# A change to a kernel

A Trainium2 kernel in raw Bass. Each change is traced through the code before it is run; then its result is given, and at the end why.

## The inputs

From the reference program:

~~~python
kernel_name = 'mk_early_fusion_d1_tok_img256_r4_9ddec7'
~~~

The reference program's inputs, by name, type and shape:

~~~text
x: float32 [8, 3, 64, 64]
txt: float32 [8, 77, 64]
L0_tok_ln1_g: float32 [192]
L0_tok_ln1_b: float32 [192]
L0_tok_W1: float32 [192, 64]
L0_tok_b1: float32 [64]
L0_tok_ln2_g: float32 [64]
L0_tok_ln2_b: float32 [64]
L0_tok_Wp1: float32 [64, 64]
L0_tok_bp1: float32 [64]
L0_tok_lnp_g: float32 [64]
L0_tok_lnp_b: float32 [64]
L0_tok_Wp2: float32 [64, 64]
L0_tok_bp2: float32 [64]
L0_attn_x_mix: float32 [6, 64]
L0_attn_W_r: float32 [64, 64]
L0_attn_W_k: float32 [64, 64]
L0_attn_W_v: float32 [64, 64]
L0_attn_W_o: float32 [64, 64]
L0_attn_A_w: float32 [64, 64]
L0_attn_B_w: float32 [64, 64]
L0_attn_b_w: float32 [64]
L0_attn_A_a: float32 [64, 64]
L0_attn_B_a: float32 [64, 64]
L0_attn_b_a: float32 [64]
L0_attn_A_g: float32 [64, 128]
L0_attn_B_g: float32 [128, 64]
L0_attn_k_k: float32 [64]
L0_attn_k_a: float32 [64]
L0_attn_r_k: float32 [64]
L0_attn_gn_w: float32 [64]
L0_attn_gn_b: float32 [64]
L0_ffn_Wg: float32 [64, 8]
L0_ffn_bg: float32 [8]
L0_ffn_bias: float32 [8]
L0_ffn_W1: float32 [8, 64, 128]
L0_ffn_b1: float32 [8, 128]
L0_ffn_W2: float32 [8, 128, 64]
L0_ffn_b2: float32 [8, 64]
~~~

## The kernel

This version passes the check below. Parts that the changes do not touch are left out, as marked.

~~~python
from contextlib import ExitStack
import numpy as np
import concourse.bass as bass
from concourse import mybir
F32 = mybir.dt.float32
F32R = mybir.dt.float32r
ALU = mybir.AluOpType
ACT = mybir.ActivationFunctionType
AX = mybir.AxisListType
P = 128
D = 64
BATCH = 8
# ... lines 13 to 23 left out
NU = 1 + NIMG + NTXT
# ... lines 25 to 40 left out
CONST, NCONST = columns(("ident", P), ("masks", 2 * P), ("suffix", P), ("m1", P),
                        *((f"m{l}", P) for l in LEVELS), ("seq", J), ("block", J * D),
                        ("tri", E * E), ("fold", D))
# ... lines 44 to 52 left out
def constants():
# ... lines 54 to 58 left out
    t[:, CONST["ident"]] = np.eye(P)
    t[:, CONST["masks"]] = np.concatenate([su, iu], 1)
# ... lines 61 to 72 left out
    t[:, CONST["fold"]] = np.tile(np.eye(D), (2, 1))
# ... lines 74 to 79 left out
def build(nc, patches, text, consts, pick, rows, cols, tokw, attw, w1, w2, out):
    ctx = ExitStack()
    with ctx:
# ... lines 83 to 102 left out
        ident = const("ident")
# ... lines 104 to 139 left out
        RR = two("RR", [P, G, D])
# ... lines 141 to 143 left out
        MM = SQ
# ... lines 145 to 148 left out
        LVHA = [two(f"LVHA{i}_", [P, 2, G, D]) for i in range(2)]
        HAT = two("HAT", [P, 3, G, D])
        BP = [two(f"BP{i}_", [P, G, D]) for i in range(2)]
        KP = two("KP", [P, G, D])
        FAB = [two(f"FAB{i}_", [P, 4, P]) for i in range(2)]
# ... lines 154 to 159 left out
        EJ = [two(f"EJ{i}_", [P, J]) for i in range(2)]
# ... lines 161 to 200 left out
        PS = ctx.enter_context(nc.psum_tensor("PS", [P, 8, 512], F32))
        def sems(names):
            return [sem(n) for n in names.split()]
        l_patch, l_text, l_ident, l_const, l_pick, l_rows, l_cols, l_tokw, l_attw, l_w1, l_w2 = sems(
            "l_patch l_text l_ident l_const l_pick l_rows l_cols l_tokw l_attw l_w1 l_w2")
# ... lines 206 to 217 left out
        (lvov_ready, lv_ready, uw_ready, uwc_ready, vb_ready, ub_ready, de_ready, fold_ready, hov_ready, hoc_ready,
         t_ready,
         lrb_ready, bpb_ready, bp_ready, rr_ready, k2_ready, gb_ready, blocks, dve1, pool1) = sems(
             "lvov_ready lv_ready uw_ready uwc_ready vb_ready ub_ready de_ready fold_ready hov_ready hoc_ready "
             "t_ready "
             "lrb_ready bpb_ready bp_ready rr_ready k2_ready gb_ready blocks dve1 pool1")
        y_ready, ysb_ready, pp_ready, pu_ready, qq_ready, q_ready = (
            sems(f"{n}0 {n}1") for n in ("y_ready", "ysb_ready", "pp_ready", "pu_ready", "qq_ready", "q_ready"))
        s_ready, ops_ready, sps_ready, oo_ready = sems("s_ready ops_ready sps_ready oo_ready")
        (mv2_ready, rs2_ready, og_ready, ogt_ready, ogtc_ready, att_ready, mv3_ready, rs3_ready, xn_ready,
         x1_ready, rank_ready, xr_ready, xd_ready, x2t_ready, xhl_ready, lg_ready, ls_ready, pex_ready,
         cf_ready, cr_ready, cp_ready, ct_ready, ctc_ready) = sems(
             "mv2_ready rs2_ready og_ready ogt_ready ogtc_ready att_ready mv3_ready rs3_ready xn_ready "
             "x1_ready rank_ready xr_ready xd_ready x2t_ready xhl_ready lg_ready ls_ready pex_ready "
             "cf_ready cr_ready cp_ready ct_ready ctc_ready")
        z_ready, c_ready, relu_done, hc_done, y_done, y_sum, ys_ready, fin_ready, fin_done, stored = sems(
            "z_ready c_ready relu_done hc_done y_done y_sum ys_ready fin_ready fin_done stored")
        dve2, pool2 = sems("dve2 pool2")
        block = ctx.enter_context(nc.Block())
        class Chain:
            def __init__(self, eng, s):
                self.eng, self.s, self.n = eng, s, 0
            def mark(self, ins):
                self.n += 1
                ins.then_inc(self.s, 1)
                return self.n
            def wait(self, n):
                self.eng.wait_ge(self.s, n)
            def link(self, ins):
                self.wait(self.mark(ins))
        SLOT = [0, 1, 2, 1, 2, 1] + list(range(NU - NTXT, NU))
        HQ = [2 * (k % NIMG) for k in range(3 * NIMG)] + [2 * NIMG + 2 * t for t in range(NTXT)]
        def skip(*_):
            pass
        def level(r, li, levels):
            return r * levels + li + 1
        SLOTS = ((NU - 2, NU - 1), (0, 1), (2, 3))
        def bank(s, i):
            return PS[:, 3 * s + i, :]
        def wide(r, s):
            return PS[:, 6 + s, :] if r else bank(s, 1)
        DONE = {u: 2 * r + s + 1 for r, us in enumerate(SLOTS) for s, u in enumerate(us)}
        LAST = NU - 1
        STEPS = NCH - 1
        def without(u, r, s):
            return 2 * r + s + 1 - (2 * r + s + 1 >= DONE[u])
        IMAGE, TEXT = range(4), range(4, 10)
# ... lines 265 to 478 stand in the diff
        @block.sync
        def _(sp):
            sp.dma_start(PT[:, :, :], patches).then_inc(l_patch, 16)
            sp.dma_start(KC[:, 0:P], consts[:, 0:P]).then_inc(l_ident, 16)
            sp.dma_start(KC[:, P:], consts[:, P:]).then_inc(l_const, 16)
            sp.dma_start(AW[:, :], attw).then_inc(l_attw, 16)
            sp.dma_start(W1raw, w1).then_inc(l_w1, 16)
            sp.dma_start(W2[:, :], w2).then_inc(l_w2, 16)
            width = HALF * D
            for u in range(2 * GROUPS):
                sp.wait_ge(fin_done, u + 1)
                sp.dma_start(out[:, u * width:(u + 1) * width],
                             H1[:, u * HALF:(u + 1) * HALF, :].rearrange("p q d -> p (q d)")).then_inc(stored, 16)
            sp.wait_ge(stored, 16 * 2 * GROUPS)
        @block.gpsimd
        def _(pool):
            c0 = Chain(pool, pool0)
            c0.link(nc.gpsimd.memset(half[:, :], -0.5))
            c0.link(nc.gpsimd.memset(XT[D:P, 0, :, :, 0:1], 0.0))
            for s in range(2):
                c0.link(nc.gpsimd.memset(TH[s][D:P, :], 0.0))
                last = nc.gpsimd.memset(TH[s][D:D + 1, :], 1.0)
                if s == 0:
                    c0.link(last)
            last.then_inc(memsets, 1)
            pool.wait_ge(memsets, 1)
            def rsqrt0(i, tiles):
                t = slice(tiles.start, tiles.stop)
                pool.wait_ge(var_ready, i + 1)
                c0.link(nc.gpsimd.tensor_scalar(rs0[:, t, :], mv0[:, t, 1:2], EPS, None, ALU.add))
                nc.gpsimd.tensor_tensor(rs0[:, t, :], rs0[:, t, :], half[:, 0:len(tiles)].unsqueeze(2), ALU.pow)\
                    .then_inc(rs_ready, 1)
            def patch():
                rsqrt0(0, IMAGE)
            def texts():
                rsqrt0(1, TEXT)
            def factors():
                nc.gpsimd.memset(PK[:, :].bitcast(F32), 0.0)
                for s in range(2):
                    last = nc.gpsimd.memset(CT[s][:, :].bitcast(F32), 0.0)
                last.then_inc(zeros, 1)
                pool.wait_ge(w_rounded, 1)
                nc.gpsimd.tensor_tensor(W1l[:, :], W1raw, W1h[:, :].bitcast(F32), ALU.subtract).then_inc(w_rest, 1)
# ... lines 522 to 537 left out
            def image(i):
                if i % 2 == 0:
                    rsqrt0(2 + i // 2, IMAGE)
# ... lines 541 to 544 left out
            def proj(r, s):
                pool.wait_ge(sgt_ready, 2 * r + (s + 1))
                nc.gpsimd.tensor_scalar(SG[s][:, :], SG[s][:, :], 0.5, 0.5, ALU.mult, ALU.add)\
                    .then_inc(sg_ready, 1)
            def lora(r, s):
                pool.wait_ge(ss_ready, 2 * r + (s + 1))
                c1.link(nc.gpsimd.tensor_scalar(RN[s][:, :, :], SS[s][:, :, :], 1e-24, None, ALU.max))
                nc.gpsimd.tensor_tensor(RN[s][:, :, :], RN[s][:, :, :], half[:, 0:G].unsqueeze(2), ALU.pow)\
                    .then_inc(rn_ready, 1)
                pool.wait_ge(rk_ready, 2 * r + (s + 1))
                pool.wait_ge(l_rows, 16)
                nc.gpsimd.tensor_tensor(RR[s][:, :, :], RK[s][:, :, 0, :], row("r_k"), ALU.mult)\
                    .then_inc(rr_ready, 1)
            def cum(r, s):
                pool.wait_ge(l_const, 16)
                pool.wait_ge(rk_ready, 2 * r + (s + 1))
                for g in range(G):
                    last = block(VB[s][:, g, :, :], RK[s][:, g, 2:3, :])
                last.then_inc(vb_ready, 1)
            def gates(r, s):
# ... lines 565 to 575 left out
            def fuse(r, s):
                u = SLOTS[r][s]
                if u not in (0, LAST):
                    pool.wait_ge(qq_ready[s], level(r, 3, 4))
                    nc.gpsimd.tensor_tensor(DE[s], const("fold").unsqueeze(1).to_broadcast([P, J, D]),
# ... lines 581 to 587 left out
                pool.wait_ge(hoc_ready, 2 * r + (s + 1))
# ... lines 589 to 605 left out
            def stats(i):
                pool.wait_ge(mv2_ready, i + 1)
                rsqrt(mv2, ve2, rs2, GN_EPS, rs2_ready)
            def att(i):
                pool.wait_ge(mv3_ready, i + 1)
                rsqrt(mv3, ve3, rs3, EPS, rs3_ready)
            run(patch=patch, texts=texts, factors=factors, image=image, proj=proj, lora=lora, cum=cum, gates=gates,
                fuse=fuse, stats=stats, att=att)
        @block.scalar
        def _(act):
# ... lines 616 to 638 left out
            def image(i):
# ... lines 640 to 651 left out
            def proj(r, s):
# ... lines 653 to 661 left out
            def lora(r, s):
                act.wait_ge(za_ready, 2 * r + (s + 1))
                nc.scalar.activation(TA[s][:, :, :], ZA[s][:, :, :], ACT.Tanh, scale=0.5).then_inc(ta_ready, 1)
                act.wait_ge(wg_ready, 2 * r + (s + 1))
                nc.scalar.activation(TWd[s][:, :, :], wide(r, s)[:, 0:2 * G * D].rearrange(
                    "p (g w d) -> p g w d", g=G, w=2)[:, :, 0, :], ACT.Tanh, scale=0.5).then_inc(tw_ready, 1)
            def cum(r, s):
                act.wait_ge(cum_ready, 2 * r + (s + 1))
                if r:
                    act.wait_ge(kp_ready, 2 * (r - 1) + (s + 1))
                nc.scalar.activation(EX[s][:, :, :, :].rearrange("p w g d -> p (w g d)"),
                                     bank(s, 0)[:, 0:3 * P], ACT.Exp)
                nc.scalar.activation(EJ[r % 2][s][:, :], bank(s, 0)[:, 3 * P:3 * P + J], ACT.Exp)
                nc.scalar.activation(NN[s][:, :, :].rearrange("p g d -> p (g d)"), bank(s, 0)[:, 0:P],
                                     ACT.Exp, scale=-1.0).then_inc(ex_ready, 1)
            def hats(r, s):
                act.wait_ge(ft_ready, 2 * r + (s + 1))
                copy(FAB[r % 2][s][:, :, :].rearrange("p w t -> p (w t)"), bank(s, 0)).then_inc(ftc_ready, 1)
            def turn(r, s):
                act.wait_ge(p1t_ready, 2 * r + (s + 1))
                copy(PI[s][:, :, :].rearrange("p g t -> p (g t)"), bank(s, 0)[:, 0:G * P]).then_inc(p1_ready, 1)
            def tlt(r, li, s):
                if li < 3:
                    act.wait_ge(pp_ready[s], level(r, li, 3))
                    copy(PI[s][:, :, :].rearrange("p g t -> p (g t)"), bank(s, 2)[:, 0:G * P])\
                        .then_inc(pu_ready[s], 1)
                act.wait_ge(qq_ready[s], level(r, li, 4))
                copy(QT[s][:, :, :].rearrange("p g t -> p (g t)"), bank(s, 1)[:, 0:G * P]).then_inc(q_ready[s], 1)
            def apply(r, s):
                act.wait_ge(lvov_ready, 2 * r + (s + 1))
                copy(ARCH[:, SLOTS[r][s], ARC["OV"].start:ARC["H"].stop], bank(s, 1)[:, P:4 * P])
                copy(LVHA[r % 2][s][:, 0, :, :], pairs(bank(s, 1)[:, 0:P])).then_inc(lv_ready, 1)
            def out(r, s):
                act.wait_ge(uw_ready, 2 * r + (s + 1))
                copy(UW[s].rearrange("p g w d -> p (g w d)"), bank(s, 2)[:, 0:2 * P]).then_inc(uwc_ready, 1)
            def fuse(r, s):
                act.wait_ge(fold_ready, 2 * r + (s + 1))
                if r:
                    act.wait_ge(hov_ready, 2 * (r - 1) + (s + 1))
                kept = P if SLOTS[r][s] == LAST else P + BLK
                copy(HO[s][:, 0:kept], bank(s, 2)[:, 0:kept]).then_inc(hoc_ready, 1)
            def heads(i):
                act.wait_ge(ogt_ready, i + 1)
                copy(OGT[:, :, :].rearrange("p c t -> p (c t)"), PS[:, OUT_BANK[i], 0:T * P]).then_inc(ogtc_ready, 1)
            def split(i):
                act.wait_ge(xn_ready, i + 1)
                copy(XD[:, :, 0, :], XN[:, :, :]).then_inc(xr_ready, 1)
            def feat(i, h):
                act.wait_ge(x2t_ready, 2 * i + h + 1)
                copy(XHL[i][:, h * HALF:(h + 1) * HALF, :].rearrange("p q t -> p (q t)"),
                     PS[:, FFN_BANK[i], 0:HALF * P])\
                    .then_inc(xhl_ready, 1)
            def rank(i):
                act.wait_ge(ls_ready, i + 1)
                nc.scalar.activation(PX[:, :, :], LS[:, :, :], ACT.Exp).then_inc(pex_ready, 1)
            def parts(i):
                act.wait_ge(cf_ready, i + 1)
                copy(CP[:, :, 0, :].bitcast(F32R), CF[:, i * Q:(i + 1) * Q, :]).then_inc(cr_ready, 1)
            def weights(i, h):
                act.wait_ge(ct_ready, 2 * i + h + 1)
                copy(CT[i % 2][0:2 * E, h * HALF * P:(h + 1) * HALF * P], PS[0:2 * E, FFN_BANK[i], 0:HALF * P])\
                    .then_inc(ctc_ready, 1)
            def front(u, h):
                for e in range(4 * h, 4 * h + 4):
                    x = E * u + e
                    act.wait_ge(z_ready, x + 1)
                    if x >= 2:
                        act.wait_ge(hc_done, x - 1)
                    nc.scalar.activation(RL[x % 2][:, :], PS[:, Z_BANK[x % 2], 0:HALF * P], ACT.Relu,
                                         bias=CL[:, COLS["b1e"]][:, e:e + 1]).then_inc(relu_done, 1)
            def back(u, h):
                if h == 0:
                    return
                act.wait_ge(y_sum, u + 1)
                if u:
                    act.wait_ge(fin_ready, u)
                copy(YS[:, :], PS[:, Y_BANK, 0:HALF * P]).then_inc(ys_ready, 1)
            run(texts=texts, factors=factors, image=image, proj=proj, lora=lora, cum=cum, hats=hats, turn=turn,
                apply=apply, tlt=tlt, out=out, fuse=fuse, heads=heads, split=split, feat=feat, rank=rank, parts=parts, weights=weights,
                front=front, back=back)
        @block.vector
        def _(dve):
            V = nc.vector
            TT, TS, STT = V.tensor_tensor, V.tensor_scalar, V.scalar_tensor_tensor
# ... lines 746 to 808 left out
            def image(i):
# ... lines 810 to 840 left out
            def proj(r, s):
                dve.wait_ge(rk_ready, 2 * r + (s + 1))
                TT(ZA[s][:, :, :], RK[s][:, :, 3, :], row("b_a"), ALU.add).then_inc(za_ready, 1)
                kk[s] = c1.mark(TT(KK[s][:, :, :], RK[s][:, :, 1, :], row("k_k"), ALU.mult))
                c1.wait(kk[s])
                c1.link(TT(SQ[s][:, :, :], KK[s][:, :, :], KK[s][:, :, :], ALU.mult))
                V.tensor_reduce(SS[s][:, :, :], SQ[s][:, :, :], AX.X, ALU.add).then_inc(ss_ready, 1)
            def lora(r, s):
                dve.wait_ge(tw_ready, 2 * r + (s + 1))
                TS(LW[s][:, :, :], TWd[s][:, :, :], DECAY / 2, DECAY / 2, ALU.mult, ALU.add).then_inc(w_ready, 1)
            def cum(r, s):
# ... lines 852 to 863 left out
                mm = c1.mark(TT(MM[s][:, :, :], RR[s][:, :, :], K2[s][:, :, :], ALU.mult))
                c1.wait(kn[s])
                b2[s] = c1.mark(STT(B2[s][:, :, :], TA[s][:, :, :], 1.0, KN[s][:, :, :], ALU.add, ALU.mult))
                c1.wait(mm)
                bon[s] = c1.mark(V.tensor_reduce(BON[s][:, :, :], MM[s][:, :, :], AX.X, ALU.add))
            def hats(r, s):
# ... lines 870 to 880 left out
            def gates(r, s):
                kept = ARCH[:, SLOTS[r][s]:SLOTS[r][s] + 1, :]
# ... lines 883 to 893 left out
            def products(r, s):
                dve.wait_ge(l_const, 16)
                dve.wait_ge(l_ident, 16)
                masks = const("masks")
                for g in range(G):
                    dve.wait_ge(l_ready, 4 * r + (2 * s + g + 1))
                    last = TT(AT[s][:, g, :], bank(s, 2 - g)[:, 0:P], masks[:, 0:P], ALU.mult)
                c1.link(last)
                c1.link(TT(AT[s][:, :, :], AT[s][:, :, :], twice(ident), ALU.add))
                TT(QT[s][:, :, :], AT[s][:, :, :], twice(const("m1")), ALU.mult).then_inc(q_ready[s], 1)
            def keep(r, s):
                masks = const("masks")
                if r:
                    dve.wait_ge(fold_ready, 2 * (r - 1) + (s + 1))
                for g in range(G):
                    L = bank(s, 2 - g)
                    TT(LKT[s][:, g, :, :].rearrange("p w t -> p (w t)"), L[:, 2 * P:4 * P], masks, ALU.mult)
                    last = TT(BL[s][:, g, BLK:], L[:, P:2 * P], masks[:, P:2 * P], ALU.mult)
                last.then_inc(lrb_ready, 1)
            def lt(r, li, s):
                dve.wait_ge(y_ready[s], level(r, li, 4))
                TT(YI[s][:, :, :], pairs(bank(s, 2)[:, 0:G * P]), twice(const(f"m{LEVELS[li]}")), ALU.mult)\
                    .then_inc(ysb_ready[s], 1)
            m = Chain(dve, dve2)
            def fuse(r, s):
                u = SLOTS[r][s]
# ... lines 920 to 942 left out
            def read(k):
                dve.wait_ge(hov_ready, DONE[SLOT[k]])
                dve.wait_ge(ops_ready, k)
                TT(OO[:, G * k:G * (k + 1), :], pairs(PS[:, SCAN_BANK[1], 0:P]),
                   pairs(ARCH[:, SLOT[k], ARC["OV"]]), ALU.add).then_inc(oo_ready, 1)
# ... lines 948 to 956 left out
            def stats(i):
                dve.wait_ge(hov_ready, DONE[0])
                dve.wait_ge(oo_ready, (i + 1) * T - 1)
                variances_of(lambda q: OO[:, i * Q + q, :], st2, mv2, mv2_ready)
            def centre(i):
                dve.wait_ge(mv2_ready, i + 1)
                for q in range(Q):
                    last = STT(X1[:, q, :], OO[:, i * Q + q, :], mv2[:, q, 0:1], arch(i, q, "GW"),
                               ALU.subtract, ALU.mult)
                last.then_inc(x1_ready, 1)
            def heads(i):
                dve.wait_ge(x1_ready, i + 1)
                dve.wait_ge(rs2_ready, i + 1)
                for q in range(Q):
                    last = STT(OG[:, q, :], X1[:, q, :], rs2[:, q, :], arch(i, q, "GB"), ALU.mult, ALU.add)
                last.then_inc(og_ready, 1)
            def att(i):
                dve.wait_ge(att_ready, i + 1)
                for c in range(T):
                    h = HQ[i * T + c]
                    last = TT(H1[:, i * Q + G * c:i * Q + G * (c + 1), :], HT[:, h:h + G, :],
                              pairs(PS[:, OUT_BANK[i], c * P:(c + 1) * P]), ALU.add)
                m.link(last)
                variances_of(lambda q: H1[:, i * Q + q, :], st3, mv3, mv3_ready)
            def split(i):
                dve.wait_ge(mv3_ready, i + 1)
                m.link(TT(XN[:, :, :], H1[:, i * Q:(i + 1) * Q, :], mv3[:, :, 0:1].to_broadcast([P, Q, D]),
                          ALU.subtract))
                dve.wait_ge(rs3_ready, i + 1)
                TT(XN[:, :, :], XN[:, :, :], rs3[:, :, :].to_broadcast([P, Q, D]), ALU.mult).then_inc(xn_ready, 1)
            def rest(i):
                dve.wait_ge(xn_ready, i + 1)
                dve.wait_ge(xr_ready, i + 1)
                TT(XD[:, :, 1, :], XN[:, :, :], XD[:, :, 0, :].bitcast(F32), ALU.subtract).then_inc(xd_ready, 1)
            def per_tile(ap):
                return ap.to_broadcast([P, Q, E])
            def rank(i):
# ... lines 994 to 1009 left out
            def choose(i):
# ... lines 1011 to 1016 left out
            def parts(i):
# ... lines 1018 to 1021 left out
            def front(u, h):
# ... lines 1023 to 1030 left out
            def fold(u):
                dve.wait_ge(fin_ready, u + 1)
                h = H1[:, u * HALF:(u + 1) * HALF, :]
                TT(h, h, PS[:, FIN_BANK, 0:HALF * D].rearrange("p (q d) -> p q d", q=HALF), ALU.add)\
                    .then_inc(fin_done, 1)
            run(patch=patch, texts=texts, factors=factors, image=image, proj=proj, lora=lora, cum=cum, hats=hats,
                gates=gates, products=products, keep=keep, lt=lt, fuse=fuse, step=step, read=read,
                stats=stats, centre=centre, heads=heads, att=att, split=split, rest=rest, rank=rank, choose=choose,
                parts=parts, front=front, fold=fold)
        @block.tensor
        def _(pe):
            mm = nc.tensor.matmul
            def transpose(dst, src):
                return nc.tensor.transpose(dst, src, ident)
            def patch():
                pe.wait_ge(l_ident, 16)
                pe.wait_ge(xh_ready, 1)
                for h in range(2):
                    for q in range(4):
                        last = transpose(PS[0:PH, 6 + h, q * P:(q + 1) * P], xh0[:, q, h * PH:(h + 1) * PH])
                last.then_inc(tr_ready, 1)
            def doubled(dst, q):
                return transpose(dst, XHD[:, q, :, :].rearrange("p w d -> p (w d)"))
            def texts():
                pe.wait_ge(xhd_ready, 1)
                for i, q in enumerate(TEXT):
                    last = doubled(PS[:, i // 4, (i % 4) * P:(i % 4 + 1) * P], q)
                last.then_inc(xtr_ready, 1)
                pe.wait_ge(l_attw, 16)
                mm(PS[:, 2, 0:D], AW[0:D, ATTW["A_aT"]], AW[0:D, ATTW["B_a"]], start=True, stop=True)\
                    .then_inc(aab_ready, 1)
            def image(i):
                if i == 0:
                    pe.wait_ge(l_tokw, 16)
                    pe.wait_ge(nt_ready, 1)
                    for q in IMAGE:
                        for h in range(2):
                            last = mm(PS[:, 6, q * D:(q + 1) * D], xT0[0:PH, h, q * P:(q + 1) * P],
                                      TW[0:PH, TOKW["W1"]][:, h * D:(h + 1) * D], start=h == 0, stop=h == 1)
                    last.then_inc(mm_ready, 1)
                if i in (2, 4):
                    pe.wait_ge(nt_ready, i // 2 + 1)
                    for c in range(2):
                        last = mm(PS[:, 6, c * P:(c + 1) * P], nT0[:, c, :], TW[:, TOKW[("Wp1", "Wp2")[i // 2 - 1]]],
                                  start=True, stop=True)
                    last.then_inc(mm_ready, 1)
                if i in (1, 3):
                    pe.wait_ge(xh_ready, i // 2 + 2)
                    for c in range(2):
                        last = transpose(PS[:, 7, c * P:(c + 1) * P],
                                         n0[:, 2 * c:2 * c + 2, :].rearrange("p g d -> p (g d)"))
                    last.then_inc(tr_ready, 1)
                if i == 5:
                    pe.wait_ge(xh_ready, 4)
                    for q in IMAGE:
                        last = doubled(PS[:, 7, q * P:(q + 1) * P], q)
                    last.then_inc(tr_ready, 1)
# ... lines 1088 to 1093 stand in the diff
                    pe.wait_ge(memsets, 1)
                if r < 2:
                    pe.wait_ge(xt_dve, r + 1)
                    pe.wait_ge(xt_act, r + 1)
                if r:
                    pe.wait_ge(p1_ready, 2 * (r - 1) + (s + 1))
                    pe.wait_ge(gb_ready, 2 * (r - 1) + (s + 1))
                x = XT[:, SLOTS[r][s], :, :, :].rearrange("p g j c -> p (g j c)")
                for g in range(G):
                    last = mm(bank(s, 0)[:, g * 4 * D:(g + 1) * 4 * D], tile(x, g), Wproj[:, :],
                              start=True, stop=True)
                last.then_inc(proj_ready, 1)
                mm(wide(r, s)[0:D, 0:G * P], Wlora[:, 0:D], x, start=True, stop=True)
                mm(wide(r, s)[:, G * P:2 * G * P], Wlora[:, D:D + P], x, start=True, stop=True)\
                    .then_inc(hid_ready, 1)
            def lora(r, s):
                pe.wait_ge(th_ready, 2 * r + (s + 1))
                pe.wait_ge(sg_ready, 2 * r + (s + 1))
                for g in range(G):
                    o = wide(r, s)[:, g * 2 * D:(g + 1) * 2 * D]
                    mm(o[:, 0:D], tile(TH[s], g), AW[:, ATTW["B_w"]], start=True, stop=True)
                    last = mm(o[:, D:2 * D], tile(SG[s], g), AW[:, ATTW["B_g"]], start=True, stop=True)
                last.then_inc(wg_ready, 1)
            def cum(r, s):
                pe.wait_ge(l_const, 16)
                pe.wait_ge(w_ready, 2 * r + (s + 1))
                lw = LW[s][:, :, :].rearrange("p g d -> p (g d)")
                for i, m in enumerate((masks[:, P:2 * P], masks[:, 0:P], const("suffix"))):
                    mm(bank(s, 0)[:, i * P:(i + 1) * P], m, lw, start=True, stop=True)
                for g in range(G):
                    last = mm(bank(s, 0)[g * D:(g + 1) * D, 3 * P:3 * P + J], LW[s][:, g, :], const("seq"),
                              start=True, stop=True)
                last.then_inc(cum_ready, 1)
            def hats(r, s):
                pe.wait_ge(hat_ready, 2 * r + (s + 1))
                for w, hat in enumerate((LVHA[r % 2][s][:, 1, :, :], *(HAT[s][:, w, :, :] for w in range(3)))):
                    last = transpose(bank(s, 0)[:, w * P:(w + 1) * P], hat.rearrange("p g d -> p (g d)"))
                last.then_inc(ft_ready, 1)
            def products(r, s):
                pe.wait_ge(ftc_ready, 2 * r + (s + 1))
                if r:
                    pe.wait_ge(q_ready[s], level(r - 1, 4, 5))
                    pe.wait_ge(t_ready, without(0, r - 1, s))
                    pe.wait_ge(hoc_ready, 2 * (r - 1) + (s + 1))
                if r == 0:
                    pe.wait_ge(gb_ready, 2 * r + (s + 1))
                for w in range(2):
                    for g in range(G):
                        rows_g = slice(g * D, (g + 1) * D)
                        last = mm(bank(s, 2 - g)[:, 2 * w * P:2 * (w + 1) * P], FAB[r % 2][s][rows_g, 2 + w, :],
# ... lines 1144 to 1146 left out
            def turn(r, s):
                pe.wait_ge(q_ready[s], level(r, 0, 5))
                pe.wait_ge(ftc_ready, 2 * r + (s + 1))
                for g in range(G):
                    last = transpose(bank(s, 0)[:, g * P:(g + 1) * P], QT[s][:, g, :])
                last.then_inc(p1t_ready, 1)
            def apply(r, s):
# ... lines 1154 to 1156 left out
                for g in range(G):
                    mm(bank(s, 1)[:, g * D:(g + 1) * D], LKT[s][:, g, 0, :], RK[s][:, g, 2, :],
                       start=True, stop=True)
                    mm(bank(s, 1)[:, P + g * D:P + (g + 1) * D], LKT[s][:, g, 1, :], RK[s][:, g, 2, :],
                       start=True, stop=True)
                    last = mm(bank(s, 1)[g * D:(g + 1) * D, 2 * P:4 * P], KP[s][:, g, :],
                              VB[s][:, g, :, :].rearrange("p j d -> p (j d)"), start=True, stop=True)
                last.then_inc(lvov_ready, 1)
            def lt(r, li, s):
# ... lines 1166 to 1170 left out
                for g in range(G):
                    last = mm(bank(s, 2)[:, g * P:(g + 1) * P], AT[s][:, g, :], PI[s][:, g, :],
                              start=True, stop=True)
                last.then_inc(y_ready[s], 1)
            def tlt(r, li, s):
# ... lines 1176 to 1179 left out
                if li < 3:
                    for g in range(G):
                        last = mm(bank(s, 2)[:, g * P:(g + 1) * P], QT[s][:, g, :], YI[s][:, g, :],
                                  start=True, stop=True)
                    last.then_inc(pp_ready[s], 1)
                for g in range(G):
                    last = mm(bank(s, 1)[:, g * P:(g + 1) * P], YI[s][:, g, :], QT[s][:, g, :],
                              start=True, stop=True)
                last.then_inc(qq_ready[s], 1)
            def out(r, s):
                pe.wait_ge(lv_ready, 2 * r + (s + 1))
                pe.wait_ge(q_ready[s], level(r, 4, 5))
                for g in range(G):
                    last = mm(bank(s, 2)[:, g * P:(g + 1) * P], QT[s][:, g, :],
                              LVHA[r % 2][s][:, :, g, :], start=True, stop=True)
                last.then_inc(uw_ready, 1)
            def fuse(r, s):
                u = SLOTS[r][s]
# ... lines 1198 to 1200 left out
                if u:
                    for g in range(G):
                        mm(bank(s, 1)[g * D:(g + 1) * D, first:BLK + P], UW[s][:, g, 1, :], BL[s][:, g, first:],
                           start=True, stop=True)
                if u != LAST:
                    pe.wait_ge(ub_ready, without(LAST, r, s))
                    for g in range(G):
                        mm(bank(s, 2)[g * D:(g + 1) * D, P:P + BLK], BP[r % 2][s][:, g, :],
                           UB[s][:, g, :, :].rearrange("p j d -> p (j d)"), start=True, stop=True)
                for g in range(G):
                    last = mm(bank(s, 2)[:, g * D:(g + 1) * D], BL[s][:, g, BLK:], UW[s][:, g, 0, :],
# ... lines 1212 to 1215 left out
            def step(k):
# ... lines 1217 to 1224 left out
                for j in range(J):
                    last = mm(PS[:, SCAN_BANK[0], j * D:(j + 1) * D], t[:, j * P:(j + 1) * P],
                              state(k)[:, j * D:(j + 1) * D], start=True, stop=True)
                last.then_inc(sps_ready, 1)
            def read(k):
# ... lines 1230 to 1238 left out
                for g in range(G):
                    for j in range(J):
                        last = mm(PS[j * C:(j + 1) * C, SCAN_BANK[1], g * D:(g + 1) * D],
# ... lines 1242 to 1244 left out
            def heads(i):
                if i == 0:
                    pe.wait_ge(hoc_ready, NU)
# ... lines 1248 to 1253 left out
            def att(i):
                pe.wait_ge(ogtc_ready, i + 1)
                for c in range(T):
                    last = mm(PS[:, OUT_BANK[i], c * P:(c + 1) * P], OGT[:, c, :], AW[:, ATTW["W_o"]],
                              start=True, stop=True)
                last.then_inc(att_ready, 1)
            def feat(i, h):
# ... lines 1261 to 1269 left out
            def rank(i):
                pe.wait_ge(hi_ready, 1)
                pe.wait_ge(lo_ready, 1)
                pe.wait_ge(xhl_ready, 2 * i + 2)
                for q in range(Q):
                    last = mm(PS[:, FFN_BANK[i], q * 2 * E:(q + 1) * 2 * E], XHL[i][:, q, :], WgH[:, :],
                              start=True, stop=True)
                last.then_inc(lg_ready, 1)
            def weights(i, h):
# ... lines 1279 to 1288 left out
            def front(u, h):
                if u == 0 and h == 0:
                    pe.wait_ge(w_rounded, 1)
                    pe.wait_ge(w_rest, 1)
                    pe.wait_ge(pick_ready, 1)
                    pe.wait_ge(zeros, 1)
                if h == 0:
                    pe.wait_ge(xhl_ready, u + 1)
                    pe.wait_ge(ctc_ready, u + 1)
                half = slice(u % 2 * HALF, (u % 2 + 1) * HALF)
                xhl = XHL[u // 2][:, half, :].rearrange("p q t -> p (q t)")
                for pair in (0, 2):
                    for e in (4 * h + pair, 4 * h + pair + 1):
                        x = E * u + e
                        if x >= 2:
                            pe.wait_ge(relu_done, x - 1)
                        z = PS[:, Z_BANK[x % 2], 0:HALF * P]
                        mm(z, W1h[:, e * EH:(e + 1) * EH], xhl, start=True, stop=False)
                        mm(z, W1l[:, e * EH:(e + 1) * EH], xhl, start=False, stop=True).then_inc(z_ready, 1)
                    for e in (4 * h + pair, 4 * h + pair + 1):
                        x = E * u + e
                        if x >= 2:
                            pe.wait_ge(hc_done, x - 1)
                        mm(PS[:, C_BANK[x % 2], 0:HALF * P], PK[:, e * P:(e + 1) * P], gates_of(u),
                           start=True, stop=True).then_inc(c_ready, 1)
            def back(u, h):
                if h == 0:
                    if u == 0:
                        pe.wait_ge(l_w2, 16)
                        pe.wait_ge(mv3_ready, 2)
                    else:
                        pe.wait_ge(ys_ready, u)
                for e in range(4 * h, 4 * h + 4):
                    pe.wait_ge(hc_done, E * u + e + 1)
                    mm(PS[(e % 2) * D:(e % 2 + 1) * D, Y_BANK, 0:HALF * P], W2[:, e * D:(e + 1) * D],
                       HC[e], start=e < 2, stop=False).then_inc(y_done, 1)
                if h:
                    mm(PS[:, Y_BANK, 0:HALF * P], PK[:, E * P:(E + 1) * P], gates_of(u), start=False, stop=True)                        .then_inc(y_sum, 1)
            def fold(u):
                pe.wait_ge(ys_ready, u + 1)
                if u:
                    pe.wait_ge(fin_done, u)
                for t in range(HALF):
                    last = mm(PS[:, FIN_BANK, t * D:(t + 1) * D], YS[:, t * P:(t + 1) * P], const("fold"),
                              start=True, stop=True)
# ... lines 1334 to 1340 stand in the diff
    from concourse import mybir as _mybir
    from concourse.bass_utils import run_bass_kernel_spmd as _run
    w = {name.replace("L0_", ""): _np.asarray(a) for name, a in inputs.items()}
    def packed(height, layout, width, **parts):
        t = _np.zeros((height, width), _np.float32)
        for name, a in parts.items():
            t[:a.shape[0], layout[name]] = a
        return t
    def twice(a):
        return _np.concatenate([a, a], 0)
    def diagonal(a):
        t = _np.zeros((2, D, 2, D), _np.float32)
        t[0, :, 0] = t[1, :, 1] = a
        return t.reshape(P, P)
    side = IMG // 8
    patches = w["x"].reshape(BATCH, 3, side, 8, side, 8).transpose(0, 2, 4, 3, 5, 1).reshape(BATCH, IMG, PATCH)
    patches = patches.reshape(G, J, NIMG, C, PATCH).transpose(1, 3, 2, 0, 4).reshape(P, NIMG * G, PATCH)
    text = _np.zeros((BATCH, NTXT * C, D), _np.float32)
    text[:, :TXT] = w["txt"]
    text = text.reshape(G, J, NTXT, C, D).transpose(1, 3, 2, 0, 4).reshape(P, NTXT * G, D)
    rows = packed(1, ROWS, NROWS, b1=w["tok_b1"][None], bp1=w["tok_bp1"][None], bp2=w["tok_bp2"][None],
                  k_k=w["attn_k_k"][None], k_a=w["attn_k_a"][None], r_k=w["attn_r_k"][None],
                  gn_w=w["attn_gn_w"][None], gn_b=w["attn_gn_b"][None], b_a=w["attn_b_a"][None],
                  bg=w["ffn_bg"][None], bias=w["ffn_bias"][None])
    cols = packed(P, COLS, NCOLS, ln1_g=w["tok_ln1_g"].reshape(2, PH).T, ln1_b=w["tok_ln1_b"].reshape(2, PH).T,
                  ln2_g=twice(w["tok_ln2_g"][:, None]), ln2_b=twice(w["tok_ln2_b"][:, None]),
                  lnp_g=twice(w["tok_lnp_g"][:, None]), lnp_b=twice(w["tok_lnp_b"][:, None]),
                  mix=twice(w["attn_x_mix"].T), b1e=w["ffn_b1"].T)
    tokw = packed(P, TOKW, NTOKW, W1=w["tok_W1"].reshape(2, PH, D).transpose(1, 0, 2).reshape(PH, 2 * D),
                  Wp1=diagonal(w["tok_Wp1"]), Wp2=diagonal(w["tok_Wp2"]))
    b2 = _np.zeros((2, E, P), _np.float32)
    b2[:, :, :D] = w["ffn_b2"]
    attw = packed(P, ATTW, NATTW, rkv=twice(_np.concatenate([w["attn_W_r"], w["attn_W_k"], w["attn_W_v"]], 1)),
                  A_w=twice(w["attn_A_w"]), A_g=twice(w["attn_A_g"]),
                  A_aT=_np.concatenate([w["attn_A_a"].T] * 2, 1), B_a=w["attn_B_a"],
                  B_w=_np.concatenate([w["attn_B_w"], w["attn_b_w"][None]], 0), B_g=w["attn_B_g"],
                  W_o=diagonal(w["attn_W_o"]), Wg=twice(w["ffn_Wg"]), b2=b2.reshape(2 * E, P))
    w1 = twice(w["ffn_W1"].transpose(1, 0, 2).reshape(D, E * EH))
    w2 = w["ffn_W2"].transpose(1, 0, 2).reshape(EH, E * D)
    nc = _bacc.Bacc("TRN2", target_bir_lowering=False, num_devices=1)
    arrays, args = {}, []
    for name, a in (("patches", patches), ("text", text), ("consts", constants()), ("pick", picks()),
                    ("rows", rows), ("cols", cols), ("tokw", tokw), ("attw", attw), ("w1", w1), ("w2", w2)):
# ... lines 1384 to 1391 left out
~~~

## The check

Each version is built for the chip and then run in the instruction-level simulator with its race detector on. The run must end, and the outputs must be finite and agree with the reference within bounds. A version can fail by a data race, a semaphore race, a deadlock, NaN or inf, wrong values, a read of memory that it has not written, or a refusal by the build. The simulator fills memory that was never written with NaN and refuses most reads of bytes that still belong to an earlier tile.

## Change 1, to the kernel above

~~~diff
--- before.py
+++ after.py
@@ -265,214 +265,228 @@
         SCAN_BANK, Z_BANK, C_BANK, Y_BANK, FIN_BANK = (6, 7), (3, 4), (5, 0), 1, 2
         OUT_BANK = (2, 1, 7)
         FFN_BANK = (2, 6, 7)
+        WARM_BANK = 5
         def run(patch=skip, texts=skip, factors=skip, image=skip, proj=skip, lora=skip, cum=skip, hats=skip,
                 gates=skip, products=skip, keep=skip, turn=skip, apply=skip, lt=skip, tlt=skip, out=skip, fuse=skip,
                 step=skip, read=skip, stats=skip, centre=skip, heads=skip, att=skip, split=skip, rest=skip,
-                feat=skip, rank=skip, choose=skip, parts=skip, weights=skip, front=skip, back=skip, fold=skip):
+                feat=skip, rank=skip, choose=skip, parts=skip, weights=skip, front=skip, back=skip, fold=skip, warm=skip):
             patch()
             texts()
             factors()
+            proj(0, 0)
+            proj(0, 1)
             image(0)
-            proj(0, 0)
+            lora(0, 0)
+            warm(6)
             image(1)
-            proj(0, 1)
-            lora(0, 0)
+            cum(0, 0)
+            warm(1)
+            image(2)
             lora(0, 1)
-            cum(0, 0)
+            warm(2)
+            hats(0, 0)
+            warm(3)
+            gates(0, 0)
+            image(3)
+            products(0, 0)
+            warm(1)
             cum(0, 1)
-            image(2)
-            hats(0, 0)
-            gates(0, 0)
+            warm(4)
             hats(0, 1)
-            image(3)
             gates(0, 1)
-            products(0, 0)
+            keep(0, 0)
+            image(4)
+            turn(0, 0)
             products(0, 1)
-            turn(0, 0)
-            keep(0, 0)
             keep(0, 1)
-            turn(0, 1)
-            image(4)
             apply(0, 0)
             lt(0, 0, 0)
-            lt(0, 0, 1)
+            turn(0, 1)
             apply(0, 1)
             image(5)
             tlt(0, 0, 0)
+            lt(0, 0, 1)
+            proj(1, 0)
+            lt(0, 1, 0)
+            proj(1, 1)
             tlt(0, 0, 1)
-            lt(0, 1, 0)
+            tlt(0, 1, 0)
             lt(0, 1, 1)
-            tlt(0, 1, 0)
+            lt(0, 2, 0)
+            lora(1, 0)
             tlt(0, 1, 1)
-            proj(1, 0)
-            lt(0, 2, 0)
-            proj(1, 1)
+            lora(1, 1)
+            tlt(0, 2, 0)
             lt(0, 2, 1)
-            tlt(0, 2, 0)
-            lora(1, 0)
+            cum(1, 0)
+            cum(1, 1)
             tlt(0, 2, 1)
-            cum(1, 0)
-            lora(1, 1)
             lt(0, 3, 0)
             lt(0, 3, 1)
-            cum(1, 1)
             tlt(0, 3, 1)
             tlt(0, 3, 0)
+            hats(1, 0)
             out(0, 0)
-            hats(1, 0)
             out(0, 1)
             hats(1, 1)
             fuse(0, 0)
             fuse(0, 1)
             products(1, 0)
+            keep(1, 0)
             products(1, 1)
             turn(1, 0)
-            keep(1, 0)
             gates(1, 0)
+            lt(1, 0, 0)
             keep(1, 1)
+            gates(1, 1)
+            apply(1, 0)
+            proj(2, 0)
+            tlt(1, 0, 0)
             turn(1, 1)
-            apply(1, 0)
-            gates(1, 1)
-            proj(2, 0)
             apply(1, 1)
-            lt(1, 0, 0)
+            lt(1, 0, 1)
+            lt(1, 1, 0)
+            lora(2, 0)
+            tlt(1, 0, 1)
             proj(2, 1)
-            lt(1, 0, 1)
-            tlt(1, 0, 0)
-            tlt(1, 0, 1)
-            lt(1, 1, 0)
             lt(1, 1, 1)
-            lora(2, 0)
             tlt(1, 1, 0)
             tlt(1, 1, 1)
+            lt(1, 2, 0)
             cum(2, 0)
+            lt(1, 2, 1)
+            tlt(1, 2, 0)
             lora(2, 1)
-            lt(1, 2, 0)
-            lt(1, 2, 1)
+            lt(1, 3, 0)
+            tlt(1, 2, 1)
+            tlt(1, 3, 0)
+            out(1, 0)
             cum(2, 1)
-            tlt(1, 2, 0)
-            tlt(1, 2, 1)
-            lt(1, 3, 0)
+            hats(2, 0)
             lt(1, 3, 1)
-            tlt(1, 3, 0)
+            fuse(1, 0)
             tlt(1, 3, 1)
-            out(1, 0)
-            hats(2, 0)
+            hats(2, 1)
+            products(2, 0)
             out(1, 1)
-            hats(2, 1)
-            fuse(1, 0)
+            keep(2, 0)
+            turn(2, 0)
+            fuse(1, 1)
+            lt(2, 0, 0)
             gates(2, 0)
-            fuse(1, 1)
+            products(2, 1)
+            keep(2, 1)
             gates(2, 1)
-            products(2, 0)
-            products(2, 1)
-            turn(2, 0)
+            apply(2, 0)
             turn(2, 1)
-            keep(2, 0)
-            keep(2, 1)
-            apply(2, 0)
-            lt(2, 0, 0)
+            tlt(2, 0, 0)
             apply(2, 1)
             lt(2, 0, 1)
-            tlt(2, 0, 0)
+            lt(2, 1, 0)
+            tlt(2, 0, 1)
+            tlt(2, 1, 0)
+            lt(2, 1, 1)
+            lt(2, 2, 0)
+            tlt(2, 1, 1)
+            tlt(2, 2, 0)
+            lt(2, 2, 1)
+            lt(2, 3, 0)
+            tlt(2, 2, 1)
+            tlt(2, 3, 0)
+            out(2, 0)
             step(1)
-            tlt(2, 0, 1)
-            lt(2, 1, 0)
             read(1)
-            lt(2, 1, 1)
-            tlt(2, 1, 0)
-            tlt(2, 1, 1)
-            lt(2, 2, 0)
-            lt(2, 2, 1)
-            tlt(2, 2, 0)
-            tlt(2, 2, 1)
-            lt(2, 3, 0)
-            tlt(2, 3, 0)
+            fuse(2, 0)
             lt(2, 3, 1)
-            out(2, 0)
-            tlt(2, 3, 1)
-            out(2, 1)
-            fuse(2, 0)
             step(2)
             read(2)
+            tlt(2, 3, 1)
             stats(0)
             step(3)
             centre(0)
-            fuse(2, 1)
             read(3)
             step(4)
-            heads(0)
+            out(2, 1)
             read(4)
             step(5)
+            fuse(2, 1)
+            read(5)
+            warm(5)
+            heads(0)
+            stats(1)
+            warm(1)
             att(0)
-            read(5)
             step(6)
-            stats(1)
+            read(6)
+            warm(1)
             split(0)
-            read(6)
+            rest(0)
             centre(1)
-            rest(0)
+            read(7)
             step(7)
+            warm(2)
             feat(0, 0)
-            read(7)
             feat(0, 1)
+            warm(1)
             heads(1)
             rank(0)
-            read(8)
+            warm(1)
+            att(1)
+            warm(10)
             choose(0)
-            att(1)
-            split(1)
             parts(0)
             weights(0, 0)
+            split(1)
+            read(8)
+            rest(1)
             stats(2)
-            rest(1)
-            centre(2)
             front(0, 0)
             feat(1, 0)
+            weights(0, 1)
+            centre(2)
+            front(0, 1)
             feat(1, 1)
+            back(0, 0)
             heads(2)
-            front(0, 1)
+            rank(1)
+            back(0, 1)
+            front(1, 0)
             att(2)
-            rank(1)
-            back(0, 0)
+            fold(0)
+            front(1, 1)
+            back(1, 0)
+            split(2)
             choose(1)
-            weights(0, 1)
-            front(1, 0)
             parts(1)
-            back(0, 1)
-            split(2)
+            back(1, 1)
             rest(2)
             weights(1, 0)
             feat(2, 0)
-            front(1, 1)
-            fold(0)
-            feat(2, 1)
-            back(1, 0)
+            fold(1)
             weights(1, 1)
             front(2, 0)
+            feat(2, 1)
+            front(2, 1)
             rank(2)
-            back(1, 1)
-            front(2, 1)
-            fold(1)
+            back(2, 0)
             choose(2)
-            back(2, 0)
+            back(2, 1)
             front(3, 0)
             parts(2)
-            back(2, 1)
+            fold(2)
+            front(3, 1)
             weights(2, 0)
-            front(3, 1)
-            fold(2)
+            back(3, 0)
+            back(3, 1)
+            front(4, 0)
+            fold(3)
+            front(4, 1)
             weights(2, 1)
-            back(3, 0)
-            front(4, 0)
-            back(3, 1)
-            front(4, 1)
-            fold(3)
             back(4, 0)
+            back(4, 1)
             front(5, 0)
-            back(4, 1)
+            fold(4)
             front(5, 1)
-            fold(4)
             back(5, 0)
             back(5, 1)
             fold(5)
@@ -1088,6 +1102,10 @@
             masks = const("masks")
             def tile(t, g):
                 return t[:, g * P:(g + 1) * P]
+            def warm(n):
+                pe.wait_ge(l_const, 16)
+                for _ in range(n):
+                    mm(PS[:, WARM_BANK, 0:2 * P], ident, masks, start=True, stop=True)
             def proj(r, s):
                 if r == 0:
                     pe.wait_ge(mix_ready, 1)
@@ -1334,7 +1352,7 @@
                 last.then_inc(fin_ready, 1)
             run(patch=patch, texts=texts, image=image, proj=proj, lora=lora, cum=cum, hats=hats, products=products,
                 turn=turn, apply=apply, lt=lt, tlt=tlt, out=out, fuse=fuse, step=step, read=read, heads=heads, att=att,
-                feat=feat, rank=rank, weights=weights, front=front, back=back, fold=fold)
+                feat=feat, rank=rank, weights=weights, front=front, back=back, fold=fold, warm=warm)
 def kernel(**inputs):
     import numpy as _np
     import concourse.bacc as _bacc
~~~

### Trace

1. The hunks, in the diff's order.
 - A new constant `WARM_BANK = 5`, and `run` gains `warm=skip`.
 - The shared schedule is reordered for all engines. `warm(n)` calls fall between stages, thirteen or more of them; the first group precedes `products(0, 1)` and the second starts after `fuse(2, 1)` and `read(5)`.
 - The tensor engine defines `warm(n)`: a wait on `l_const`, then n matmuls `mm(PS[:, WARM_BANK, 0:2 * P], ident, masks, start=True, stop=True)`. It touches PSUM bank 5, columns 0 to 255, all partitions, and raises no semaphore.
 - The tensor engine's `run` call passes `warm=warm`.

2. Operands of `warm`. `ident` is [128, 128], `masks` is [128, 256], and the output is 256 fp32 columns, 1 KiB inside one 2 KiB bank. `patch` waits on `l_ident`, and `warm` waits on `l_const`, whose DMA fills `KC[:, P:]`. `cum` already multiplies with slices of `masks`, and transposes use `ident`. Both operands are loaded and of the right shape.

3. Constants. `IMAGE, TEXT = range(4), range(4, 10)` with G = 2 gives NIMG = 2, NTXT = 3, NU = 6. Then `SLOTS` is ((4, 5), (0, 1), (2, 3)), `SLOT` is [0, 1, 2, 1, 2, 1, 3, 4, 5], and `DONE` is 4→1, 5→2, 0→3, 1→4, 2→5, 3→6.

4. Who uses bank 5? `bank(s, i)` is `PS[:, 3 * s + i, :]`, so bank 5 is `bank(1, 2)`. It serves `products(r, 1)` and `keep(r, 1)` for g = 0, `lt` and `tlt` of s = 1, `out(r, 1)`, `fuse(r, 1)`, and `C_BANK[0]` of `front`.

5. Early warms. Does anything read bank 5 before `products(0, 1)`? `texts` uses banks 0, 1 and 2, `image` 6 and 7, `proj(0, s)` banks 0, 1, 3 and 4. The warms of 6, 1, 2, 3, 1 and 4 matmuls all precede `products(0, 1)` on the same queue. The Trainium skill's tensor engine page says matmuls start and complete in program order, so those writes land before the products. The printed lines show no other user of the bank in that stretch.

6. Shared counters under the reorder. `turn`, `gates`, `products`, `keep`, `apply`, `out` and `fuse` each still go (0,0), (0,1), (1,0), (1,1), (2,0), (2,1). So `2 * r + s + 1` targets keep meaning. `proj(1, 0)` asks `p1_ready` 1 and `gb_ready` 1, and `turn(0, 0)` and `gates(0, 0)` stand earlier; `proj(1, 1)` asks 2 of each, and `turn(0, 1)` and `gates(0, 1)` stand earlier. `products(2, 0)` asks `hoc_ready` 3, after `fuse(1, 0)`; `products(2, 1)` asks 4, after `fuse(1, 1)`. No cycle shows here.

7. `lt(1, 0, 0)` now comes before `apply(1, 0)`, as does `lt(2, 0, 0)` before `apply(2, 0)`. `lt` writes bank 2 columns 0 to 255, and vector `keep` reads columns 128 to 511 of it. Could the `lrb_ready` wait stand only in `apply`? The waits of both are left out. The earlier schedule ran `lt(0, 0, 1)` before `apply(0, 1)`, which suggests that `lt` is guarded by itself, but this stays open.

8. Scan and statistics. `stats(i)` asks `oo_ready` (i + 1)·T − 1: 2, 5, 8. `stats(0)` stands after `read(2)`, `stats(1)` after `read(5)`, `stats(2)` after `read(8)`. `heads(2)` and `att(2)` use bank 7 after `read(8)`, and feat(1, 0) uses bank 6 after `step(7)`. The order suits these.

9. The first late warm. The tensor order is `out(2, 1)`, `read(4)`, `step(5)`, `fuse(2, 1)`, `read(5)`, `warm(5)`, `heads(0)`. `fuse(2, 1)` writes `bank(s, 2)[:, g * D:(g + 1) * D]` and, since unit 3 is not `LAST`, columns from P on; this is bank 5. It is consumed by the scalar engine: `act.wait_ge(fold_ready, 6)`, then `copy(HO[s][:, 0:kept], bank(s, 2)[:, 0:kept]).then_inc(hoc_ready, 1)`, which reads bank 5 columns 0 to P + BLK − 1. `warm(5)` writes columns 0 to 255 of the same bank and partitions. What makes the tensor engine wait for `hoc_ready` 6?

10. `warm` itself waits only on `l_const`, long satisfied. `heads(0)` carries `pe.wait_ge(hoc_ready, NU)`, the value 6 that is needed, but it stands after `warm(5)`. So only `read(5)` could close it, and its waits are left out. Its data are state 5 and unit `SLOT[5]` = 1, whose `DONE` is 4, not 6. State 5 comes from `step(5)`, which precedes `fuse(2, 1)` on every engine. Bank 7 is released by `read(4)` on the vector engine (`oo_ready`), also earlier than `fuse(2, 1)`. Nothing that `read(5)` consumes depends on the scalar copy of unit 3. Vector `read(5)` does follow vector `fuse(2, 1)`, but tensor `read(5)` is its producer through `ops_ready`, so that does not hold back the tensor queue.

11. Timing does not rescue it. The copy starts only once the last `fuse(2, 1)` matmul has signalled, and the tensor queue goes on through the small `read(5)` matmuls to `warm(5)`. The Trainium skill's PSUM page says engines on one bank and quadrant at the same time raise `PSUM_COLLISION`, and asks for semaphores by bank. Moreover, `start=True` overwrites the sums that `HO` is to hold.

12. Later warms. Those after `heads(0)` are behind `hoc_ready` 6 and so behind the last printed reader of bank 5. `front(0, 0)` reuses bank 5 as `C_BANK[0]` after `warm(10)` in tensor order. Those are ordered.

13. The back half. `back(0, 0)` asks `mv3_ready` 2, given by `att(1)`, which stands earlier, so bank 1 is free. `front(2, 0)` asks `ctc_ready` 3, after `weights(1, 0)`; `front(4, 0)` asks 5, after `weights(2, 0)`; `front(5, 0)` asks 6, after `weights(2, 1)`. No hang appears.

14. Weighing. The expected failure is an unordered write of bank 5 by `warm(5)` against the scalar read of `fuse(2, 1)`'s result. It rests on `hoc_ready` 6 being awaited only in `heads(0)`, one stage too late. The remaining doubt is the unprinted waits of `read`. The forecast is a data race.

Verdict before the run: it fails with a data race (chance of passing: 24 in 100).

### Result

The version failed with a data race.

~~~text
PsumBankConflict: PSUM bank conflict (core 0): Activation READ(PS) and the earlier PE WRITE(PS) both use PSUM bank 5, partitions 0-31, and nothing orders them: the earlier instruction is PE instruction #467 and engine Activation is only synchronized with PE instructions through #454.
Prior Instruction I-2523 :  PE Matmult out=[dt.float32@PS_set+2560:[[4096, 128], [1, 256]]] in=[dt.float32@KC_set+128:[[1540, 128], [1, 256]], dt.float32@KC_set:[[1540, 128], [1, 128]]] start_tensor_calc=True stop_tensor_calc=True tile_size=(128, 128) tile_position=(0, 0) 
Current Instruction I-586 : ACT TensorCopy wait:S[hov_ready]>=4 out=[dt.float32@HO1_set:[[384, 128], [1, 384]]] in=[dt.float32@PS_set+2560:[[4096, 128], [1, 384]]]  update:S[hoc_ready]++1
~~~

## Trying a fix

Steps 9 and 10 found it. Offset 2560 is bank 5; I-2523 (#467) is `warm(5)`, thirteen PE instructions past #454: eight of `read(5)`, five warms. I-586, waiting `hov_ready` 4, is the unit 3 copy into `HO1`. This one warm needs `hoc_ready` at `NU`; later ones follow `heads(0)`.

~~~diff
--- before.py
+++ after.py
@@ -412,5 +412,5 @@
             fuse(2, 1)
             read(5)
-            warm(5)
+            warm(5, NU)
             heads(0)
             stats(1)
@@ -1103,5 +1103,7 @@
             def tile(t, g):
                 return t[:, g * P:(g + 1) * P]
-            def warm(n):
+            def warm(n, copied=0):
+                if copied:
+                    pe.wait_ge(hoc_ready, copied)
                 pe.wait_ge(l_const, 16)
                 for _ in range(n):
~~~

The sixth `hoc_ready` increment comes with the conflicting copy, so the warm matmuls now follow its read. No cycle appears: the scalar copy needs the tensor `fuse(2, 1)`, which is already issued, and `hov_ready` 4 from earlier fusions; `heads(0)` asks the same count next. `skip` takes the extra argument on the other engines. The remaining risk is a fault in the reordered back half, which this race hid; its printed waits look consistent. Chance of passing: 85 in 100.

The patched version passed the check.

In the simulator the one wait ends the race, and the back half runs through; no chip run was made. It cures the fault: the fill now follows the scalar copy, the last printed read of bank 5 before it. It adds little order, because `heads(0)` awaits the same count, but `warm(5, NU)` can no longer overlap that copy. The cause's split of thirteen into eight and five takes #454 as the end of `fuse(2, 1)`, which the message does not name, and counts `read(5)` from lines that are partly left out.

## Why change 1 failed

The rule, from the message and the Trainium skill's PSUM page, is that two engines on one bank and quadrant need a semaphore between them. Before the change, `pe.wait_ge(hoc_ready, NU)` in `heads(0)` preceded any reuse of bank 5 after `fuse(2, 1)`. A chip could also give wrong results: that page reports errors and wrong read data on overlap, and `start=True` replaces sums not yet copied. No chip run is shown.

The trace in hindsight. The forecast was right, and steps 9 and 10 decided it. Two statements are false. Step 14 says `hoc_ready` 6 is "awaited only in `heads(0)`". Pool's `fuse` also has `pool.wait_ge(hoc_ready, 2 * r + (s + 1))`, which is 6 for (2, 1). It does not hold the tensor queue, so the finding stands. Step 10 says that state 5 "comes from `step(5)`", but the printed tensor `step(k)` multiplies by `state(k)`, so `step(5)` uses state 5, which must come from an earlier stage; that stage too precedes `fuse(2, 1)`, so the conclusion is unchanged. Step 10 rested on the left-out waits of `read`; the message settles that they do not order the copy. Step 7 left `lt` before `apply` open, with only the old order as a hint that it is guarded; the patched version leaves that order alone and passed, which clears it for the simulator only.

To carry over. When matmuls are added to a PSUM bank that other stages share, find at each call every earlier read or write of that bank and quadrant by another engine, and check that the tensor queue has waited for it, directly or through a chain of waits, before the added matmul and not in a stage after it.
